# A change to a kernel

A Trainium2 kernel in raw Bass. Each change is traced through the code before it is run; then its result is given, and at the end why.

## The inputs

From the reference program:

~~~python
kernel_name = 'mk_adj_resnorm_d1_adj_256_233329'
_drawn_inputs = setup_inputs
def setup_inputs(seed: int = 0):
    np.random.seed(seed)
    _w = jnp.asarray
    def _rec_inputs():
        import jax
        import jax.numpy as jnp
        _gk = jax.random.key(seed)
        x = -0.0005207 + 1.001 * jax.random.normal(jax.random.fold_in(_gk, 1), (8, 2048, 256), jnp.float32)
        _a = jax.random.bernoulli(jax.random.fold_in(_gk, 2), 0.0078125, (8, 2048, 2048))
        _a = jnp.logical_or(_a, jnp.swapaxes(_a, -1, -2))
        _a = jnp.logical_or(_a, jnp.eye(2048, dtype=bool))
        _af = _a.astype(jnp.float32)
        _af = _af * jax.random.uniform(jax.random.fold_in(_gk, 3), (8, 2048, 2048), jnp.float32, 0.05, 1)
        adj = _af
        return x, adj
    x, adj = _rec_inputs()
    def _L0_gnn_setup():
        import math
        import jax, jax.numpy as jnp
        import numpy as np
        HIDDEN = 256
        HEADS = 8
        HEAD_DIM = HIDDEN // HEADS
        key = jax.random.key(seed)
        ks = jax.random.split(key, 8)
        b, n = (2, 4096)
        node_state = jax.random.normal(ks[0], (b, n, HIDDEN), dtype=jnp.float32)
        adjacency = jax.random.uniform(ks[1], (b, n, n), dtype=jnp.float32)
        s = 1.0 / math.sqrt(HIDDEN)
        Wq = jax.random.uniform(ks[2], (HIDDEN, HIDDEN), jnp.float32, -s, s)
        Wk = jax.random.uniform(ks[3], (HIDDEN, HIDDEN), jnp.float32, -s, s)
        Wv = jax.random.uniform(ks[4], (HIDDEN, HIDDEN), jnp.float32, -s, s)
        Wo = jax.random.uniform(ks[5], (HIDDEN, HIDDEN), jnp.float32, -s, s)
        bo = jax.random.uniform(ks[6], (HIDDEN,), jnp.float32, -s, s)
        return {'node_state': node_state, 'adjacency': adjacency, 'Wq': Wq, 'Wk': Wk, 'Wv': Wv, 'Wo': Wo, 'bo': bo}
    _L0_gnn_all = _L0_gnn_setup()
    _L0_gnn_in = {k: v for k, v in _L0_gnn_all.items() if k in ('Wq', 'Wk', 'Wv', 'Wo', 'bo', )}
    del _L0_gnn_all
    return {
        "x": x,
        "adj": adj,
        "L0_gnn_Wq": _L0_gnn_in["Wq"],
        "L0_gnn_Wk": _L0_gnn_in["Wk"],
        "L0_gnn_Wv": _L0_gnn_in["Wv"],
        "L0_gnn_Wo": _L0_gnn_in["Wo"],
        "L0_gnn_bo": _L0_gnn_in["bo"],
    }
def setup_inputs(seed=0):
    import zlib
    import numpy as np
    out = dict(_drawn_inputs(seed))
    spreads = {}
    factors = {}
    for name, (base, spread) in spreads.items():
        noise = np.random.default_rng([zlib.crc32(name.encode()), seed]).standard_normal(out[name].shape)
        drawn = base * np.exp(spread * noise) if base else spread * noise
        out[name] = jnp.asarray(drawn.astype(out[name].dtype))
    for name, factor in factors.items():
        out[name] = (out[name] * factor).astype(out[name].dtype)
    return out
~~~

## The kernel

This version passes the check below. Parts that the changes do not touch are left out, as marked.

~~~python
from contextlib import ExitStack
import concourse.bass as bass
from concourse import mybir
P = 128
F32 = mybir.dt.float32
F16 = mybir.dt.float16
ALU = mybir.AluOpType
ACT = mybir.ActivationFunctionType
AX_X = mybir.AxisListType.X
B, N, D, H = 8, 2048, 256, 8
HD = D // H
QC = 512
NC = N // QC
QT = QC // P
KT = N // P
HG = H // 4
NPASS = NC * HG
NU = NPASS * KT
DT = D // P
SCALE = float(HD) ** -0.5
ADJ_EPS = 1e-6
LN_EPS = 1e-5
KROWS = 3 * HD
SROWS = KROWS + 2
RING = 4
MAXP = 4 * QT * (N // 512)
MAX_STEPS = 12
LOOK = 2
def aux_items(j, u, skip_next):
    c, g = divmod(j, HG)
    items = []
    if j >= 1 and u == 1:
        items.append(("den_t", j - 1))
    if j >= 1 and u == 3:
        items.append(("rden", j - 1))
    if j >= 2 and g == 0 and 5 <= u < 5 + QT:
        items.append(("proj", c - 1, u - 5))
    if u % 2 == 0 and not (skip_next and c == NC - 1):
        items.append(("adj_t", c + 1, g * (KT // 2) + u // 2))
    if not (skip_next and j == NPASS - 1):
        items += [("max", j + 1, p) for p in range(MAXP) if p * MAX_STEPS // MAXP == u]
        if u == MAX_STEPS:
            items.append(("max_t", j + 1))
    return items
def tail_items():
    return [("den_t", NPASS - 1), ("rden", NPASS - 1)] + [("proj", NC - 1, t) for t in range(QT)]
def prologue_items():
    return ([("adj_t", 0, kt) for kt in range(KT)] + [("max", 0, p) for p in range(MAXP)]
            + [("max_t", 0)])
def attention_layer(nc, x, adj, wq, wk, wv, wo, bo, out):
    ctx = ExitStack()
    with ctx:
        def sb(name, shape, dt):
            return ctx.enter_context(nc.sbuf_tensor(name, shape, dt))
        def sem(name):
            return ctx.enter_context(nc.semaphore(name))
        parts = nc.dram_tensor("qk_parts", [4, B * D, N], F16, kind="Internal").ap()
        QHI, QLO, KHI, KLO = range(4)
        v_rows = nc.dram_tensor("v_rows", [B * N, D], F32, kind="Internal").ap()
# ... lines 60 to 87 left out
        W = QT * D
# ... lines 89 to 94 left out
        ps = ctx.enter_context(nc.psum_tensor("ps", [P, 8, 512], F32))
# ... lines 96 to 99 left out
        def aux(n):
            return ps[:, 6 + n % 2, :]
# ... lines 102 to 107 left out
        v_ps = sem("v_ps"); v_done = sem("v_done")
        hi_stored = [sem("hi_stored0"), sem("hi_stored1")]
        lo_stored = [sem("lo_stored0"), sem("lo_stored1")]
        v_stored = [sem("v_stored0"), sem("v_stored1")]
# ... lines 112 to 119 left out
        mul_a = sem("mul_a"); mul_b = sem("mul_b")
        pv_done = sem("pv_done")
        evac = sem("evac")
# ... lines 123 to 134 left out
        NCH = B * NC
        block = ctx.enter_context(nc.Block())
        def batches(engine, body):
            with engine.Fori(0, B - 1) as b:
                body(b, False)
            body(B - 1, True)
        def chunk_rows(n):
            return bass.ds(n * QC, QC)
        def adj_slice(c, kt):
            return adjT[:, c % 2, kt, :].unsqueeze(1).to_broadcast([P, 2, QC])
        def consumed(item, b):
# ... lines 146 to 152 left out
            if kind == "den_t":
                return rcp_done, NPASS * b + k + 1
            if kind == "rden":
                return attn_done, NPASS * b + k + 1
            return y_done, (NC * b + k) * QT + item[2] + 1
        @block.sync
        def _(sp):
            for w, src in enumerate((wq, wk, wv, wo)):
                sp.dma_start(w_in[:, w], src.rearrange("(o p) d -> p o d", p=P)).then_inc(w_ready, 16)
            sp.dma_start(bo_b[:, :], bo.rearrange("(a d) -> a d", a=1).to_broadcast([P, D])).then_inc(bo_ready, 16)
            def load_x(n, s):
                sp.dma_start(x_in[:, s], x_rows[chunk_rows(n), :].rearrange("(t p) d -> p t d", p=P)
                             ).then_inc(x_ready[s], 16)
            load_x(0, 0)
            load_x(1, 1)
            def project_batch(b, last):
                for c in range(NC):
                    n, s = b * NC + c, c % 2
                    if not (last and c >= NC - 2):
                        sp.wait_ge(xT_ps, DT * (n + 1))
                        load_x(n + 2, s)
                    sp.wait_ge(hi_done, 4 * (n + 1))
                    sp.wait_ge(lo_done, 4 * (n + 1))
                    for which, st, stored in ((0, hi_st, hi_stored), (1, lo_st, lo_stored)):
                        for w in range(2):
                            dst = parts[2 * w + which, bass.ds(b * D, D), c * QC:(c + 1) * QC]
                            sp.dma_start(dst.rearrange("(m p) q -> p m q", p=P), st[:, s, 2 * w:2 * w + 2]
                                         ).then_inc(stored[s], 16)
                    sp.wait_ge(v_done, n + 1)
                    sp.dma_start(v_rows[chunk_rows(n), :].rearrange("(t p) d -> p t d", p=P), v_st[:, s]
                                 ).then_inc(v_stored[s], 16)
            batches(sp, project_batch)
            for s in range(2):
                sp.wait_ge(hi_stored[s], 32 * B * NC // 2)
                sp.wait_ge(lo_stored[s], 32 * B * NC // 2)
                sp.wait_ge(v_stored[s], 16 * B * NC // 2)
            def load_k(dst, b, g, ready):
                for row, part in ((0, KHI), (1, KHI), (2, KLO)):
                    src = parts[part, bass.ds(b * D + g * P, P), :].rearrange("(h d) t -> d h t", d=HD)
                    sp.dma_start(dst[row * HD:(row + 1) * HD], src).then_inc(ready, 16)
            def load_q(b, j):
                c, g = (j % NPASS) // HG, j % HG
                row0 = b * D + (j // NPASS * D + g * P)
                for row, part in ((0, QHI), (1, QLO), (2, QHI)):
                    src = parts[part, bass.ds(row0, P), c * QC:(c + 1) * QC]
                    sp.dma_start(qst[row * HD:(row + 1) * HD, j % 2], src.rearrange("(h d) t -> d h t", d=HD)
                                 ).then_inc(q_ready[j % 2], 16)
            def load_v(b, g):
                src = v_rows[bass.ds(b * N, N), g * P:(g + 1) * P]
                sp.dma_start(vmain[:, g], src.rearrange("(k p) f -> p k f", p=P)).then_inc(v_ready[g], 16)
# ... lines 203 to 209 left out
                    sp.dma_start(qst[KROWS + r:KROWS + r + 1, j % 2], mrow[:, r, :]
                                 ).then_inc(mrow_in[j % 2], 16)
            def store(b, c):
                sp.wait_ge(ln_done, NC * b + c + 1)
                sp.dma_start(out_rows[chunk_rows(NC * b + c), :].rearrange("(t p) d -> p t d", p=P), y[:, :, :]
                             ).then_inc(out_done, 16)
            load_k(kext, 0, 0, kext_ready)
            load_q(0, 0)
# ... lines 218 to 228 left out
            def attend_batch(b, last):
                U0 = NU * b
                for j in range(NPASS):
                    c, g = divmod(j, HG)
                    for u in range(KT):
                        step = g * KT + u
                        if j == 0 and u == 0:
                            sp.wait_ge(pv_done, U0 + RING)
                            load_k(kmain[:, 1], b, 1, k_ready[1])
                            load_v(b, 1)
                        if j == 1 and u == 0 and not last:
                            sp.wait_ge(max_mm, (NPASS * b + 2) * MAXP)
                            load_k(kext, b + 1, 0, kext_ready)
                        if j == NPASS - 1 and u == 0 and not last:
                            sp.wait_ge(pv_done, U0 + j * KT + RING)
                            load_k(kmain[:, 0], b + 1, 0, k_ready[0])
                            load_v(b + 1, 0)
                        if g == 1 and u == 0:
                            sp.wait_ge(y_done, QT * (NC * b + c))
                            sp.dma_start(xres[:, :, :], x_rows[chunk_rows(NC * b + c), :]
                                         .rearrange("(t p) d -> p t d", p=P)).then_inc(xres_in, 16)
                        if step % 4 == 0:
                            piece = step // 4 + 1
                            cc, k = c + 1 + piece // (KT // 2), piece % (KT // 2)
                            if not (last and cc >= NC):
                                sp.wait_ge(adjt_mm, (NC * b + cc) * KT + 2 * k - 2)
                                load_adj(NC * b + cc, k)
                        if u == MAX_STEPS and not (last and j == NPASS - 1):
                            place_maxima(b, j + 1)
                            if j == NPASS - 1:
                                sp.wait_ge(max_mm, (NPASS * (b + 1) + 1) * MAXP)
                                load_k(kext, b + 1, 1, kext_ready)
                        if g == 0 and j >= 2 and u == 13:
                            store(b, c - 1)
                        if u == KT - LOOK and not (last and j >= NPASS - 2):
                            sp.wait_ge(st_a, U0 + (j + 1) * KT)
                            load_q(b, j + 2)
                store(b, NC - 1)
            batches(sp, attend_batch)
            sp.wait_ge(out_done, 16 * B * NC)
        @block.tensor
        def _(pe):
            pe.wait_ge(const_ready, 4)
            pe.wait_ge(w_ready, 64)
            for w in range(4):
                for k in range(DT):
# ... lines 275 to 279 left out
            def project_batch(b, last):
                for c in range(NC):
                    n, s = b * NC + c, c % 2
                    pe.wait_ge(x_ready[s], 16 * (b * (NC // 2) + c // 2 + 1))
                    pe.wait_ge(xT_done, DT * n)
                    for k in range(DT):
                        for t in range(QT):
                            mm = nc.tensor.transpose(ps[:, k, t * P:(t + 1) * P],
                                                     x_in[:, s, t, k * P:(k + 1) * P], ident[:, :])
                        mm.then_inc(xT_ps, 1)
                    pe.wait_ge(xT_done, DT * (n + 1))
                    pe.wait_ge(lo_done, 4 * n)
                    for f in range(4):
                        for k in range(DT):
                            mm = nc.tensor.matmul(ps[:, 2 + f, :], wT[:, f // 2, k, (f % 2) * P:(f % 2 + 1) * P],
                                                  xT[:, s, k, :], start=(k == 0), stop=(k == DT - 1))
                        mm.then_inc(qk_ps, 1)
                    pe.wait_ge(v_done, n)
                    for t in range(QT):
                        for k in range(DT):
                            mm = nc.tensor.matmul(ps[:, 6 + t // 2, (t % 2) * D:(t % 2 + 1) * D],
                                                  xT[:, s, k, t * P:(t + 1) * P], wT[:, 2, k, :],
                                                  start=(k == 0), stop=(k == DT - 1))
                    mm.then_inc(v_ps, 1)
            batches(pe, project_batch)
            pe.wait_ge(xT_done, DT * B * NC)
            pe.wait_ge(lo_done, 4 * B * NC)
            pe.wait_ge(v_done, B * NC)
            def aux_item(item, n, b):
                kind, k = item[0], item[1]
                bank = aux(n)
                if kind == "max":
                    p = item[2]
                    h, t, kc = p // (QT * 4), p // 4 % QT, p % 4
                    kst = kext if k in (0, 1, NPASS) else kmain[:, k % HG]
                    if p == 0:
                        pe.wait_ge(q_ready[k % 2], 48 * (NPASS // 2 * b + k // 2 + 1))
                        if k in (0, 1, NPASS):
                            pe.wait_ge(kext_ready, 48 * (2 * b + (2 if k == NPASS else k) + 1))
                        else:
                            pe.wait_ge(k_ready[k % HG], 48 * (b + 1))
                    nc.tensor.matmul(bank, qst[0:KROWS, k % 2, h, t * P:(t + 1) * P],
                                     kst[0:KROWS, h, kc * 512:(kc + 1) * 512],
                                     start=True, stop=True).then_inc(max_mm, 1)
                elif kind == "max_t":
                    pe.wait_ge(m_ready, NPASS * b + k + 1)
                    nc.tensor.transpose(bank[0:4 * QT, 0:P], m16[:, :], ident[:, :]).then_inc(maxt_mm, 1)
                elif kind == "adj_t":
                    kt = item[2]
                    if kt % 2 == 0:
                        pe.wait_ge(adj_in[kt // 2 % 2], 16 * ((NC * b + k) * (KT // 4) + kt // 4 + 1))
                    for t in range(QT):
                        mm = nc.tensor.transpose(bank[:, t * P:(t + 1) * P],
                                                 adj_nat[:, kt // 2 % 2, t, (kt % 2) * P:(kt % 2 + 1) * P],
                                                 ident[:, :])
                    mm.then_inc(adjt_mm, 1)
                elif kind == "den_t":
                    pe.wait_ge(evac, NPASS * b + k + 1)
                    for t in range(QT):
                        mm = nc.tensor.transpose(bank[:, t * P:(t + 1) * P], den_s[:, t * P:(t + 1) * P],
                                                 ident[:, :])
                    mm.then_inc(dent_mm, 1)
                elif kind == "rden":
                    pe.wait_ge(rcp_done, NPASS * b + k + 1)
                    for t in range(QT):
                        mm = nc.tensor.matmul(bank[:, t * P:(t + 1) * P],
                                              rcp32[:, t].rearrange("p h r -> p (h r)"),
                                              ident[:, :], start=True, stop=True)
                    mm.then_inc(rden_mm, 1)
                else:
                    t = item[2]
                    if t == 0:
                        pe.wait_ge(attn_done, HG * (NC * b + k + 1))
                    for g in range(HG):
                        mm = nc.tensor.matmul(bank[:, 0:D], attnT[:, g, t * P:(t + 1) * P], wT[:, 3, g, :],
                                              start=(g == 0), stop=(g == HG - 1))
                    mm.then_inc(proj_mm, 1)
            def aux_run(items, n, done, b):
                for item in items:
                    if n >= 2:
                        s, value = consumed(done[n - 2], b)
                        pe.wait_ge(s, value)
                    aux_item(item, n, b)
                    done.append(item)
                    n += 1
                return n
            def scores(b, j, u, a):
                g = j % HG
                if u == 0 and not a:
                    pe.wait_ge(mrow_in[j % 2], 32 * (NPASS // 2 * b + j // 2 + 1))
                    if j in (0, 1, NPASS):
                        pe.wait_ge(k_ready[g], 48 * (b + 1 + j // NPASS))
                for i in range(2):
                    h = i if a else 2 + i
                    mm = nc.tensor.matmul((sc_a if a else sc_b)[:, i, :], kmain[:, g, h, u * P:(u + 1) * P],
                                          qst[:, j % 2, h, :], start=True, stop=True)
                mm.then_inc(st_a if a else st_b, 1)
            aux_run(prologue_items(), 0, [], 0)
            scores(0, 0, 0, False)
            scores(0, 0, 0, True)
            pe.wait_ge(exp_b, 1)
            scores(0, 0, 1, False)
            pe.wait_ge(mul_a, 1)
            scores(0, 0, 1, True)
            def attend_batch(b, last):
                pe.wait_ge(max_red, MAXP * (NPASS * b + 1))
                pe.wait_ge(maxt_cp, NPASS * b + 1)
                pe.wait_ge(adjt_cp, KT * (NC * b + 1))
                pe.wait_ge(y_done, QT * NC * b)
                n, done = 0, []
                for j in range(NPASS):
                    g = j % HG
                    for u in range(KT):
                        U = NU * b + KT * j + u
                        ahead = divmod(KT * j + u + LOOK, KT)
                        more = not (last and ahead[0] == NPASS)
                        if more:
                            pe.wait_ge(exp_b, U + LOOK)
                            scores(b, *ahead, False)
                        if u == 0:
                            if more:
                                pe.wait_ge(mul_a, U + LOOK)
                                scores(b, *ahead, True)
                            n = aux_run(aux_items(j, u, last), n, done, b)
                            pe.wait_ge(evac, NPASS * b + j)
                            if j < HG:
                                pe.wait_ge(v_ready[g], 16 * (b + 1))
                        pe.wait_ge(mul_a, U + 1)
                        pe.wait_ge(mul_b, U + 1)
                        for h in range(4):
                            w = (pa if h < 2 else pb)[:, u % RING, h % 2, :]
                            nc.tensor.matmul(pv_ps[h * HD:(h + 1) * HD, :], vmain[:, g, u, h * HD:(h + 1) * HD],
                                             w, start=(u == 0), stop=(u == KT - 1))
                        if u > 0 and more:
                            pe.wait_ge(mul_a, U + LOOK)
                            scores(b, *ahead, True)
                        for h in range(4):
                            w = (pa if h < 2 else pb)[:, u % RING, h % 2, :]
                            mm = nc.tensor.matmul(den_ps[h * HD:(h + 1) * HD, :], ones_v[:, :], w,
                                                  start=(u == 0), stop=(u == KT - 1))
                        mm.then_inc(pv_done, 1)
                        if u > 0:
                            n = aux_run(aux_items(j, u, last), n, done, b)
                n = aux_run(tail_items(), n, done, b)
            batches(pe, attend_batch)
        @block.scalar
        def _(act):
            for w in range(4):
                act.wait_ge(wT_ps, w + 1)
                nc.scalar.activation(wT[:, w].rearrange("p k d -> p (k d)"), ps[:, w, :], ACT.Copy
                                     ).then_inc(wT_done, 1)
            def project_batch(b, last):
                for c in range(NC):
                    n, s = b * NC + c, c % 2
                    for k in range(DT):
                        act.wait_ge(xT_ps, DT * n + k + 1)
                        if k == 0:
                            act.wait_ge(v_ps, n)
                        nc.scalar.activation(xT[:, s, k, :], ps[:, k, :], ACT.Copy).then_inc(xT_done, 1)
                    act.wait_ge(hi_stored[s], 32 * (b * (NC // 2) + c // 2))
                    for f in range(4):
                        act.wait_ge(qk_ps, 4 * n + f + 1)
                        nc.scalar.activation(hi_st[:, s, f, :], ps[:, 2 + f, :], ACT.Copy).then_inc(hi_done, 1)
            batches(act, project_batch)
            act.wait_ge(v_ps, B * NC)
            for s in range(2):
                act.wait_ge(hi_stored[s], 32 * B * NC // 2)
                act.wait_ge(lo_stored[s], 32 * B * NC // 2)
                act.wait_ge(v_stored[s], 16 * B * NC // 2)
            def adjacency_out(item, n, b):
                cc, kt = item[1], item[2]
                if kt == 0 and cc > 0:
                    act.wait_ge(mul_a, NU * b + HG * KT * (cc - 1))
                    act.wait_ge(mul_b, NU * b + HG * KT * (cc - 1))
                act.wait_ge(adjt_mm, (NC * b + cc) * KT + kt + 1)
                nc.scalar.activation(adjT[:, cc % 2, kt, :], aux(n), ACT.Copy, bias=ADJ_EPS).then_inc(adjt_cp, 1)
            def exps(b, j, u):
                U = NU * b + KT * j + u
                act.wait_ge(st_b, U + 1)
                act.wait_ge(pv_done, U + 1)
                nc.scalar.activation(pb[:, u % RING], sc_b, ACT.Exp, scale=SCALE).then_inc(exp_b, 1)
                act.wait_ge(st_a, U + 1)
                nc.scalar.activation(sc_a, sc_a, ACT.Exp, scale=SCALE).then_inc(exp_a, 1)
            def normalize(b, c):
                act.wait_ge(nmean_done, NC * b + c + 1)
                for t in range(QT):
                    last = nc.scalar.activation(y[:, t, :], y[:, t, :], ACT.Identity,
                                                scale=rstd[:, t:t + 1], bias=nmean[:, t:t + 1])
                last.then_inc(ln_done, 1)
            for n, item in enumerate(prologue_items()):
                if item[0] == "adj_t":
# ... lines 471 to 473 left out
            def attend_batch(b, last):
                n = 0
                for j in range(NPASS):
                    c, g = divmod(j, HG)
                    for u in range(KT):
                        U = NU * b + KT * j + u
                        ahead = divmod(KT * j + u + LOOK, KT)
                        if not (last and ahead[0] == NPASS):
                            exps(b, *ahead)
                        for item in aux_items(j, u, last):
                            if item[0] == "adj_t":
                                adjacency_out(item, n, b)
                            n += 1
                        if g == 0 and j >= 2 and u == 12:
                            normalize(b, c - 1)
                        if u == KT - 1:
                            act.wait_ge(pv_done, U + 1 + RING)
                            act.wait_ge(attn_done, NPASS * b + j)
                            nc.scalar.activation(den_s[:, :], den_ps, ACT.Copy)
                            nc.scalar.activation(pv_s[:, :], pv_ps, ACT.Copy).then_inc(evac, 1)
                normalize(b, NC - 1)
            batches(act, attend_batch)
        @block.vector
        def _(dve):
            nc.vector.memset(kmain[KROWS:SROWS], 1.0).then_inc(const_ready, 1)
            def project_batch(b, last):
                for c in range(NC):
                    n, s = b * NC + c, c % 2
                    stored = b * (NC // 2) + c // 2
                    dve.wait_ge(lo_stored[s], 32 * stored)
                    for f in range(4):
                        dve.wait_ge(hi_done, 4 * n + f + 1)
                        nc.vector.tensor_tensor(lo_st[:, s, f, :], ps[:, 2 + f, :], hi_st[:, s, f, :],
                                                ALU.subtract).then_inc(lo_done, 1)
                    dve.wait_ge(v_stored[s], 16 * stored)
                    dve.wait_ge(v_ps, n + 1)
                    nc.vector.tensor_copy(v_st[:, s].rearrange("p t d -> p (t d)"),
                                          ps[:, 6:8, :].rearrange("p a q -> p (a q)")).then_inc(v_done, 1)
            batches(dve, project_batch)
            def weights_a(b, j, u):
                U = NU * b + KT * j + u
                c, g = divmod(j, HG)
                if g == 0:
                    dve.wait_ge(adjt_cp, (NC * b + c) * KT + u + 1)
                dve.wait_ge(pv_done, U + 1)
                dve.wait_ge(exp_a, U + 1)
                nc.vector.tensor_tensor(pa[:, u % RING], sc_a, adj_slice(c, u), ALU.mult).then_inc(mul_a, 1)
            def aux_out(item, n, b):
                kind, k = item[0], item[1]
                bank = aux(n)
                J = NPASS * b + k
                C = NC * b + k
                if kind == "max":
                    p = item[2]
                    dve.wait_ge(max_mm, J * MAXP + p + 1)
                    nc.vector.tensor_reduce(mpart[:, p:p + 1], bank, AX_X, ALU.max).then_inc(max_red, 1)
                    if p == MAXP - 1:
                        dve.wait_ge(max_red, (J + 1) * MAXP)
                        dve.wait_ge(maxt_mm, J)
                        nc.vector.tensor_reduce(m16[:, :], mpart[:, :].rearrange("p (r k) -> p r k", k=4),
                                                AX_X, ALU.max).then_inc(m_ready, 1)
                elif kind == "max_t":
                    dve.wait_ge(maxt_mm, J + 1)
                    if not isinstance(b, int) or b > 0 or k > 0:
                        dve.wait_ge(mrow_in[(k - 1) % 2], 32 * (NPASS // 2 * b + (k - 1) // 2 + 1))
                    nc.vector.tensor_scalar(mrow[:, 0, :], bank[0:4 * QT, 0:P], -1.0, None, ALU.mult
                                            ).then_inc(mhi, 1)
                    dve.wait_ge(mhi, J + 1)
                    nc.vector.scalar_tensor_tensor(mrow[:, 1, :], bank[0:4 * QT, 0:P], -1.0, mrow[:, 0, :],
                                                   ALU.mult, ALU.subtract).then_inc(maxt_cp, 1)
                elif kind == "den_t":
                    dve.wait_ge(dent_mm, J + 1)
                    nc.vector.reciprocal(rcp[:, :, :], bank.rearrange("p (t h r) -> p t h r", t=QT, h=4)[:, :, :, 0]
                                         ).then_inc(rcp_one, 1)
                    dve.wait_ge(rcp_one, J + 1)
                    nc.vector.tensor_copy(rcp32[:, :, :, :], rcp[:, :, :].unsqueeze(3).to_broadcast([P, QT, 4, HD])
                                          ).then_inc(rcp_done, 1)
                elif kind == "rden":
                    dve.wait_ge(rden_mm, J + 1)
                    nc.vector.tensor_tensor(attnT[:, k % HG, :], bank, pv_s[:, :], ALU.mult
                                            ).then_inc(attn_done, 1)
                elif kind == "proj":
                    t = item[2]
                    if t == 0:
                        dve.wait_ge(xb_done, C + 1)
                        dve.wait_ge(out_done, 16 * C)
                    dve.wait_ge(proj_mm, QT * C + t + 1)
                    nc.vector.tensor_tensor(y[:, t, :], bank[:, 0:D], xres[:, t, :], ALU.add).then_inc(y_done, 1)
                    dve.wait_ge(y_done, QT * C + t + 1)
                    nc.vector.bn_stats(stats[:, t, :], y[:, t, :]).then_inc(st_done, 1)
                    if t == QT - 1:
                        dve.wait_ge(st_done, QT * (C + 1))
                        dve.wait_ge(nmean_done, C)
                        nc.vector.tensor_tensor(mv[:, 0, :], stats[:, :, 1], stats[:, :, 4], ALU.subtract)
                        nc.vector.tensor_tensor(mv[:, 1, :], stats[:, :, 1], stats[:, :, 4], ALU.add)
                        nc.vector.tensor_tensor(mv[:, 2, :], stats[:, :, 2], stats[:, :, 5], ALU.add
                                                ).then_inc(mv_one, 1)
                        dve.wait_ge(mv_one, C + 1)
                        nc.vector.scalar_tensor_tensor(mv[:, 3, :], mv[:, 0, :], 0.25, mv[:, 0, :], ALU.mult, ALU.mult)
                        nc.vector.tensor_scalar(mv[:, 4, :], mv[:, 1, :], -0.5, None, ALU.mult)
                        nc.vector.tensor_scalar(mv[:, 5, :], mv[:, 2, :], 1.0 / D, LN_EPS, ALU.mult, ALU.add
                                                ).then_inc(mv_two, 1)
                        dve.wait_ge(mv_two, C + 1)
                        nc.vector.tensor_tensor(mv[:, 6, :], mv[:, 3, :], mv[:, 5, :], ALU.add).then_inc(var_done, 1)
            for n, item in enumerate(prologue_items()):
                aux_out(item, n, 0)
            weights_a(0, 0, 0)
            def attend_batch(b, last):
                n = 0
                for j in range(NPASS):
                    for u in range(KT):
                        if not (last and j == NPASS - 1 and u == KT - 1):
                            weights_a(b, *divmod(KT * j + u + 1, KT))
                        for item in aux_items(j, u, last):
                            aux_out(item, n, b)
                            n += 1
                for item in tail_items():
                    aux_out(item, n, b)
                    n += 1
            batches(dve, attend_batch)
        @block.gpsimd
        def _(pool):
            nc.gpsimd.memset(ident[:, :], 0.0).then_inc(ident_zero, 1)
            nc.gpsimd.memset(ones_v[:, :], 1.0).then_inc(const_ready, 1)
            nc.gpsimd.memset(minus_half[:, :], -0.5).then_inc(const_ready, 1)
            pool.wait_ge(ident_zero, 1)
            nc.gpsimd.affine_select(out=ident[:, :], in_=ident[:, :], compare_op=ALU.not_equal, fill=1.0,
                                    base=0, pattern=[[-1, P]], channel_multiplier=1).then_inc(const_ready, 1)
            pool.wait_ge(bo_ready, 16)
            pool.wait_ge(const_ready, 4)
            def weights_b(b, j, u):
                U = NU * b + KT * j + u
                c, g = divmod(j, HG)
                if g == 0:
                    pool.wait_ge(adjt_cp, (NC * b + c) * KT + u + 1)
                pool.wait_ge(exp_b, U + 1)
                nc.gpsimd.tensor_tensor(pb[:, u % RING], pb[:, u % RING], adj_slice(c, u), ALU.mult
                                        ).then_inc(mul_b, 1)
            def add_bias(b, c):
                pool.wait_ge(xres_in, 16 * (NC * b + c + 1))
                nc.gpsimd.tensor_tensor(xres[:, :, :], xres[:, :, :],
                                        bo_b[:, :].unsqueeze(1).to_broadcast([P, QT, D]), ALU.add
                                        ).then_inc(xb_done, 1)
            def norm_scalars(b, c):
                C = NC * b + c
                pool.wait_ge(var_done, C + 1)
                pool.wait_ge(ln_done, C)
                nc.gpsimd.tensor_tensor(rstd[:, :], mv[:, 6, :], minus_half[:, :], ALU.pow).then_inc(rstd_done, 1)
                pool.wait_ge(rstd_done, C + 1)
                nc.gpsimd.tensor_tensor(nmean[:, :], mv[:, 4, :], rstd[:, :], ALU.mult
                                        ).then_inc(nmean_done, 1)
            pool.sem_inc(pv_done, RING)
            weights_b(0, 0, 0)
            def attend_batch(b, last):
                for j in range(NPASS):
                    c, g = divmod(j, HG)
                    for u in range(KT):
                        if not (last and j == NPASS - 1 and u == KT - 1):
                            weights_b(b, *divmod(KT * j + u + 1, KT))
                        if g == 1 and u == 8:
                            add_bias(b, c)
                        if g == 0 and j >= 2 and u == 10:
                            norm_scalars(b, c - 1)
                norm_scalars(b, NC - 1)
            batches(pool, attend_batch)
_INS = ["x", "adj", "L0_gnn_Wq", "L0_gnn_Wk", "L0_gnn_Wv", "L0_gnn_Wo", "L0_gnn_bo"]
def kernel(**inputs):
# ... lines 641 to 646 left out
    for name in _INS:
        a = _np.ascontiguousarray(inputs[name])
        arrays[f"in_{name}"] = a
        args.append(nc.dram_tensor(f"in_{name}", a.shape, _mybir.dt.from_np(a.dtype), kind="ExternalInput").ap())
    out = nc.dram_tensor("out", (B, N, D), F32, kind="ExternalOutput")
# ... lines 652 to 655 left out
~~~

## The check

Each version is built for the chip and then run in the instruction-level simulator with its race detector on. The run must end, and the outputs must be finite and agree with the reference within bounds. A version can fail by a data race, a semaphore race, a deadlock, NaN or inf, wrong values, a read of memory that it has not written, or a refusal by the build. The simulator fills memory that was never written with NaN and refuses most reads of bytes that still belong to an earlier tile. The race detector takes semaphore waits and drains, with what follows from them, as order. Queue order serves between TensorE's matmuls and transposes, except in the row-tile case below; on another engine it does not order a compute instruction's write after an earlier compute instruction's read, whatever the distance. It also counts as data races, when nothing orders them, two engines on one PSUM bank and 32-partition quadrant, reads included; two matmuls from different row tiles of one tiling mode into one bank and quadrant; and two Pool instructions in which different Q7 cores both read or both write the same 16 partitions, the cores being counted from each operand's start partition. A wait on an engine's compute instruction covers its earlier compute instructions. Most reads of SBUF or PSUM bytes last written under another tensor's name are refused, padding included.

## Change 1, to the kernel above

~~~diff
--- before.py
+++ after.py
@@ -25,6 +25,7 @@
 RING = 4
 MAXP = 4 * QT * (N // 512)
 MAX_STEPS = 12
+LEAD = 16
 LOOK = 2
 def aux_items(j, u, skip_next):
     c, g = divmod(j, HG)
@@ -153,10 +154,12 @@
             if kind == "den_t":
                 return rcp_done, NPASS * b + k + 1
             if kind == "rden":
-                return attn_done, NPASS * b + k + 1
-            return y_done, (NC * b + k) * QT + item[2] + 1
+                return attn_done, LEAD + NPASS * b + k + 1
+            return y_done, LEAD + (NC * b + k) * QT + item[2] + 1
         @block.sync
         def _(sp):
+            for done in (*hi_stored, *lo_stored, *v_stored, out_done):
+                sp.sem_inc(done, LEAD)
             for w, src in enumerate((wq, wk, wv, wo)):
                 sp.dma_start(w_in[:, w], src.rearrange("(o p) d -> p o d", p=P)).then_inc(w_ready, 16)
             sp.dma_start(bo_b[:, :], bo.rearrange("(a d) -> a d", a=1).to_broadcast([P, D])).then_inc(bo_ready, 16)
@@ -172,20 +175,20 @@
                         sp.wait_ge(xT_ps, DT * (n + 1))
                         load_x(n + 2, s)
                     sp.wait_ge(hi_done, 4 * (n + 1))
-                    sp.wait_ge(lo_done, 4 * (n + 1))
+                    sp.wait_ge(lo_done, LEAD + 4 * (n + 1))
                     for which, st, stored in ((0, hi_st, hi_stored), (1, lo_st, lo_stored)):
                         for w in range(2):
                             dst = parts[2 * w + which, bass.ds(b * D, D), c * QC:(c + 1) * QC]
                             sp.dma_start(dst.rearrange("(m p) q -> p m q", p=P), st[:, s, 2 * w:2 * w + 2]
                                          ).then_inc(stored[s], 16)
-                    sp.wait_ge(v_done, n + 1)
+                    sp.wait_ge(v_done, LEAD + n + 1)
                     sp.dma_start(v_rows[chunk_rows(n), :].rearrange("(t p) d -> p t d", p=P), v_st[:, s]
                                  ).then_inc(v_stored[s], 16)
             batches(sp, project_batch)
             for s in range(2):
-                sp.wait_ge(hi_stored[s], 32 * B * NC // 2)
-                sp.wait_ge(lo_stored[s], 32 * B * NC // 2)
-                sp.wait_ge(v_stored[s], 16 * B * NC // 2)
+                sp.wait_ge(hi_stored[s], LEAD + 32 * B * NC // 2)
+                sp.wait_ge(lo_stored[s], LEAD + 32 * B * NC // 2)
+                sp.wait_ge(v_stored[s], LEAD + 16 * B * NC // 2)
             def load_k(dst, b, g, ready):
                 for row, part in ((0, KHI), (1, KHI), (2, KLO)):
                     src = parts[part, bass.ds(b * D + g * P, P), :].rearrange("(h d) t -> d h t", d=HD)
@@ -210,7 +213,7 @@
                     sp.dma_start(qst[KROWS + r:KROWS + r + 1, j % 2], mrow[:, r, :]
                                  ).then_inc(mrow_in[j % 2], 16)
             def store(b, c):
-                sp.wait_ge(ln_done, NC * b + c + 1)
+                sp.wait_ge(ln_done, LEAD + NC * b + c + 1)
                 sp.dma_start(out_rows[chunk_rows(NC * b + c), :].rearrange("(t p) d -> p t d", p=P), y[:, :, :]
                              ).then_inc(out_done, 16)
             load_k(kext, 0, 0, kext_ready)
@@ -244,7 +247,7 @@
                             load_k(kmain[:, 0], b + 1, 0, k_ready[0])
                             load_v(b + 1, 0)
                         if g == 1 and u == 0:
-                            sp.wait_ge(y_done, QT * (NC * b + c))
+                            sp.wait_ge(y_done, LEAD + QT * (NC * b + c))
                             sp.dma_start(xres[:, :, :], x_rows[chunk_rows(NC * b + c), :]
                                          .rearrange("(t p) d -> p t d", p=P)).then_inc(xres_in, 16)
                         if step % 4 == 0:
@@ -265,9 +268,11 @@
                             load_q(b, j + 2)
                 store(b, NC - 1)
             batches(sp, attend_batch)
-            sp.wait_ge(out_done, 16 * B * NC)
+            sp.wait_ge(out_done, LEAD + 16 * B * NC)
         @block.tensor
         def _(pe):
+            for done in (v_ps, maxt_mm):
+                pe.sem_inc(done, LEAD)
             pe.wait_ge(const_ready, 4)
             pe.wait_ge(w_ready, 64)
             for w in range(4):
@@ -281,20 +286,20 @@
                 for c in range(NC):
                     n, s = b * NC + c, c % 2
                     pe.wait_ge(x_ready[s], 16 * (b * (NC // 2) + c // 2 + 1))
-                    pe.wait_ge(xT_done, DT * n)
+                    pe.wait_ge(xT_done, LEAD + DT * n)
                     for k in range(DT):
                         for t in range(QT):
                             mm = nc.tensor.transpose(ps[:, k, t * P:(t + 1) * P],
                                                      x_in[:, s, t, k * P:(k + 1) * P], ident[:, :])
                         mm.then_inc(xT_ps, 1)
-                    pe.wait_ge(xT_done, DT * (n + 1))
-                    pe.wait_ge(lo_done, 4 * n)
+                    pe.wait_ge(xT_done, LEAD + DT * (n + 1))
+                    pe.wait_ge(lo_done, LEAD + 4 * n)
                     for f in range(4):
                         for k in range(DT):
                             mm = nc.tensor.matmul(ps[:, 2 + f, :], wT[:, f // 2, k, (f % 2) * P:(f % 2 + 1) * P],
                                                   xT[:, s, k, :], start=(k == 0), stop=(k == DT - 1))
                         mm.then_inc(qk_ps, 1)
-                    pe.wait_ge(v_done, n)
+                    pe.wait_ge(v_done, LEAD + n)
                     for t in range(QT):
                         for k in range(DT):
                             mm = nc.tensor.matmul(ps[:, 6 + t // 2, (t % 2) * D:(t % 2 + 1) * D],
@@ -302,9 +307,9 @@
                                                   start=(k == 0), stop=(k == DT - 1))
                     mm.then_inc(v_ps, 1)
             batches(pe, project_batch)
-            pe.wait_ge(xT_done, DT * B * NC)
-            pe.wait_ge(lo_done, 4 * B * NC)
-            pe.wait_ge(v_done, B * NC)
+            pe.wait_ge(xT_done, LEAD + DT * B * NC)
+            pe.wait_ge(lo_done, LEAD + 4 * B * NC)
+            pe.wait_ge(v_done, LEAD + B * NC)
             def aux_item(item, n, b):
                 kind, k = item[0], item[1]
                 bank = aux(n)
@@ -334,7 +339,7 @@
                                                  ident[:, :])
                     mm.then_inc(adjt_mm, 1)
                 elif kind == "den_t":
-                    pe.wait_ge(evac, NPASS * b + k + 1)
+                    pe.wait_ge(evac, LEAD + NPASS * b + k + 1)
                     for t in range(QT):
                         mm = nc.tensor.transpose(bank[:, t * P:(t + 1) * P], den_s[:, t * P:(t + 1) * P],
                                                  ident[:, :])
@@ -349,7 +354,7 @@
                 else:
                     t = item[2]
                     if t == 0:
-                        pe.wait_ge(attn_done, HG * (NC * b + k + 1))
+                        pe.wait_ge(attn_done, LEAD + HG * (NC * b + k + 1))
                     for g in range(HG):
                         mm = nc.tensor.matmul(bank[:, 0:D], attnT[:, g, t * P:(t + 1) * P], wT[:, 3, g, :],
                                               start=(g == 0), stop=(g == HG - 1))
@@ -379,13 +384,13 @@
             scores(0, 0, 0, True)
             pe.wait_ge(exp_b, 1)
             scores(0, 0, 1, False)
-            pe.wait_ge(mul_a, 1)
+            pe.wait_ge(mul_a, LEAD + 1)
             scores(0, 0, 1, True)
             def attend_batch(b, last):
                 pe.wait_ge(max_red, MAXP * (NPASS * b + 1))
                 pe.wait_ge(maxt_cp, NPASS * b + 1)
                 pe.wait_ge(adjt_cp, KT * (NC * b + 1))
-                pe.wait_ge(y_done, QT * NC * b)
+                pe.wait_ge(y_done, LEAD + QT * NC * b)
                 n, done = 0, []
                 for j in range(NPASS):
                     g = j % HG
@@ -396,34 +401,40 @@
                         if more:
                             pe.wait_ge(exp_b, U + LOOK)
                             scores(b, *ahead, False)
+                        items = aux_items(j, u, last)
+                        cuts = [len(items) * i // 4 for i in range(5)]
                         if u == 0:
                             if more:
-                                pe.wait_ge(mul_a, U + LOOK)
+                                pe.wait_ge(mul_a, LEAD + U + LOOK)
                                 scores(b, *ahead, True)
-                            n = aux_run(aux_items(j, u, last), n, done, b)
-                            pe.wait_ge(evac, NPASS * b + j)
+                        n = aux_run(items[cuts[0]:cuts[1]], n, done, b)
+                        if u == 0:
+                            pe.wait_ge(evac, LEAD + NPASS * b + j)
                             if j < HG:
                                 pe.wait_ge(v_ready[g], 16 * (b + 1))
-                        pe.wait_ge(mul_a, U + 1)
-                        pe.wait_ge(mul_b, U + 1)
+                        pe.wait_ge(mul_a, LEAD + U + 1)
+                        pe.wait_ge(mul_b, LEAD + U + 1)
                         for h in range(4):
                             w = (pa if h < 2 else pb)[:, u % RING, h % 2, :]
                             nc.tensor.matmul(pv_ps[h * HD:(h + 1) * HD, :], vmain[:, g, u, h * HD:(h + 1) * HD],
                                              w, start=(u == 0), stop=(u == KT - 1))
+                        n = aux_run(items[cuts[1]:cuts[2]], n, done, b)
                         if u > 0 and more:
-                            pe.wait_ge(mul_a, U + LOOK)
+                            pe.wait_ge(mul_a, LEAD + U + LOOK)
                             scores(b, *ahead, True)
+                        n = aux_run(items[cuts[2]:cuts[3]], n, done, b)
                         for h in range(4):
                             w = (pa if h < 2 else pb)[:, u % RING, h % 2, :]
                             mm = nc.tensor.matmul(den_ps[h * HD:(h + 1) * HD, :], ones_v[:, :], w,
                                                   start=(u == 0), stop=(u == KT - 1))
                         mm.then_inc(pv_done, 1)
-                        if u > 0:
-                            n = aux_run(aux_items(j, u, last), n, done, b)
+                        n = aux_run(items[cuts[3]:cuts[4]], n, done, b)
                 n = aux_run(tail_items(), n, done, b)
             batches(pe, attend_batch)
         @block.scalar
         def _(act):
+            for done in (xT_done, evac, ln_done):
+                act.sem_inc(done, LEAD)
             for w in range(4):
                 act.wait_ge(wT_ps, w + 1)
                 nc.scalar.activation(wT[:, w].rearrange("p k d -> p (k d)"), ps[:, w, :], ACT.Copy
@@ -434,23 +445,23 @@
                     for k in range(DT):
                         act.wait_ge(xT_ps, DT * n + k + 1)
                         if k == 0:
-                            act.wait_ge(v_ps, n)
+                            act.wait_ge(v_ps, LEAD + n)
                         nc.scalar.activation(xT[:, s, k, :], ps[:, k, :], ACT.Copy).then_inc(xT_done, 1)
-                    act.wait_ge(hi_stored[s], 32 * (b * (NC // 2) + c // 2))
+                    act.wait_ge(hi_stored[s], LEAD + 32 * (b * (NC // 2) + c // 2))
                     for f in range(4):
                         act.wait_ge(qk_ps, 4 * n + f + 1)
                         nc.scalar.activation(hi_st[:, s, f, :], ps[:, 2 + f, :], ACT.Copy).then_inc(hi_done, 1)
             batches(act, project_batch)
-            act.wait_ge(v_ps, B * NC)
+            act.wait_ge(v_ps, LEAD + B * NC)
             for s in range(2):
-                act.wait_ge(hi_stored[s], 32 * B * NC // 2)
-                act.wait_ge(lo_stored[s], 32 * B * NC // 2)
-                act.wait_ge(v_stored[s], 16 * B * NC // 2)
+                act.wait_ge(hi_stored[s], LEAD + 32 * B * NC // 2)
+                act.wait_ge(lo_stored[s], LEAD + 32 * B * NC // 2)
+                act.wait_ge(v_stored[s], LEAD + 16 * B * NC // 2)
             def adjacency_out(item, n, b):
                 cc, kt = item[1], item[2]
                 if kt == 0 and cc > 0:
-                    act.wait_ge(mul_a, NU * b + HG * KT * (cc - 1))
-                    act.wait_ge(mul_b, NU * b + HG * KT * (cc - 1))
+                    act.wait_ge(mul_a, LEAD + NU * b + HG * KT * (cc - 1))
+                    act.wait_ge(mul_b, LEAD + NU * b + HG * KT * (cc - 1))
                 act.wait_ge(adjt_mm, (NC * b + cc) * KT + kt + 1)
                 nc.scalar.activation(adjT[:, cc % 2, kt, :], aux(n), ACT.Copy, bias=ADJ_EPS).then_inc(adjt_cp, 1)
             def exps(b, j, u):
@@ -461,7 +472,7 @@
                 act.wait_ge(st_a, U + 1)
                 nc.scalar.activation(sc_a, sc_a, ACT.Exp, scale=SCALE).then_inc(exp_a, 1)
             def normalize(b, c):
-                act.wait_ge(nmean_done, NC * b + c + 1)
+                act.wait_ge(nmean_done, LEAD + NC * b + c + 1)
                 for t in range(QT):
                     last = nc.scalar.activation(y[:, t, :], y[:, t, :], ACT.Identity,
                                                 scale=rstd[:, t:t + 1], bias=nmean[:, t:t + 1])
@@ -488,25 +499,27 @@
                             normalize(b, c - 1)
                         if u == KT - 1:
                             act.wait_ge(pv_done, U + 1 + RING)
-                            act.wait_ge(attn_done, NPASS * b + j)
+                            act.wait_ge(attn_done, LEAD + NPASS * b + j)
                             nc.scalar.activation(den_s[:, :], den_ps, ACT.Copy)
                             nc.scalar.activation(pv_s[:, :], pv_ps, ACT.Copy).then_inc(evac, 1)
                 normalize(b, NC - 1)
             batches(act, attend_batch)
         @block.vector
         def _(dve):
+            for done in (lo_done, v_done, mul_a, y_done, attn_done):
+                dve.sem_inc(done, LEAD)
             nc.vector.memset(kmain[KROWS:SROWS], 1.0).then_inc(const_ready, 1)
             def project_batch(b, last):
                 for c in range(NC):
                     n, s = b * NC + c, c % 2
                     stored = b * (NC // 2) + c // 2
-                    dve.wait_ge(lo_stored[s], 32 * stored)
+                    dve.wait_ge(lo_stored[s], LEAD + 32 * stored)
                     for f in range(4):
                         dve.wait_ge(hi_done, 4 * n + f + 1)
                         nc.vector.tensor_tensor(lo_st[:, s, f, :], ps[:, 2 + f, :], hi_st[:, s, f, :],
                                                 ALU.subtract).then_inc(lo_done, 1)
-                    dve.wait_ge(v_stored[s], 16 * stored)
-                    dve.wait_ge(v_ps, n + 1)
+                    dve.wait_ge(v_stored[s], LEAD + 16 * stored)
+                    dve.wait_ge(v_ps, LEAD + n + 1)
                     nc.vector.tensor_copy(v_st[:, s].rearrange("p t d -> p (t d)"),
                                           ps[:, 6:8, :].rearrange("p a q -> p (a q)")).then_inc(v_done, 1)
             batches(dve, project_batch)
@@ -529,11 +542,11 @@
                     nc.vector.tensor_reduce(mpart[:, p:p + 1], bank, AX_X, ALU.max).then_inc(max_red, 1)
                     if p == MAXP - 1:
                         dve.wait_ge(max_red, (J + 1) * MAXP)
-                        dve.wait_ge(maxt_mm, J)
+                        dve.wait_ge(maxt_mm, LEAD + J)
                         nc.vector.tensor_reduce(m16[:, :], mpart[:, :].rearrange("p (r k) -> p r k", k=4),
                                                 AX_X, ALU.max).then_inc(m_ready, 1)
                 elif kind == "max_t":
-                    dve.wait_ge(maxt_mm, J + 1)
+                    dve.wait_ge(maxt_mm, LEAD + J + 1)
                     if not isinstance(b, int) or b > 0 or k > 0:
                         dve.wait_ge(mrow_in[(k - 1) % 2], 32 * (NPASS // 2 * b + (k - 1) // 2 + 1))
                     nc.vector.tensor_scalar(mrow[:, 0, :], bank[0:4 * QT, 0:P], -1.0, None, ALU.mult
@@ -556,14 +569,14 @@
                     t = item[2]
                     if t == 0:
                         dve.wait_ge(xb_done, C + 1)
-                        dve.wait_ge(out_done, 16 * C)
+                        dve.wait_ge(out_done, LEAD + 16 * C)
                     dve.wait_ge(proj_mm, QT * C + t + 1)
                     nc.vector.tensor_tensor(y[:, t, :], bank[:, 0:D], xres[:, t, :], ALU.add).then_inc(y_done, 1)
-                    dve.wait_ge(y_done, QT * C + t + 1)
+                    dve.wait_ge(y_done, LEAD + QT * C + t + 1)
                     nc.vector.bn_stats(stats[:, t, :], y[:, t, :]).then_inc(st_done, 1)
                     if t == QT - 1:
                         dve.wait_ge(st_done, QT * (C + 1))
-                        dve.wait_ge(nmean_done, C)
+                        dve.wait_ge(nmean_done, LEAD + C)
                         nc.vector.tensor_tensor(mv[:, 0, :], stats[:, :, 1], stats[:, :, 4], ALU.subtract)
                         nc.vector.tensor_tensor(mv[:, 1, :], stats[:, :, 1], stats[:, :, 4], ALU.add)
                         nc.vector.tensor_tensor(mv[:, 2, :], stats[:, :, 2], stats[:, :, 5], ALU.add
@@ -593,6 +606,8 @@
             batches(dve, attend_batch)
         @block.gpsimd
         def _(pool):
+            for done in (mul_b, nmean_done):
+                pool.sem_inc(done, LEAD)
             nc.gpsimd.memset(ident[:, :], 0.0).then_inc(ident_zero, 1)
             nc.gpsimd.memset(ones_v[:, :], 1.0).then_inc(const_ready, 1)
             nc.gpsimd.memset(minus_half[:, :], -0.5).then_inc(const_ready, 1)
@@ -617,7 +632,7 @@
             def norm_scalars(b, c):
                 C = NC * b + c
                 pool.wait_ge(var_done, C + 1)
-                pool.wait_ge(ln_done, C)
+                pool.wait_ge(ln_done, LEAD + C)
                 nc.gpsimd.tensor_tensor(rstd[:, :], mv[:, 6, :], minus_half[:, :], ALU.pow).then_inc(rstd_done, 1)
                 pool.wait_ge(rstd_done, C + 1)
                 nc.gpsimd.tensor_tensor(nmean[:, :], mv[:, 4, :], rstd[:, :], ALU.mult
~~~

### Trace

1. The hunks in order.
 - `LEAD = 16`: a new constant.
 - `consumed`: the rden and proj targets gain LEAD (attn_done, y_done).
 - sync: `sem_inc(done, LEAD)` on hi_stored, lo_stored, v_stored and out_done; waits on these and on lo_done, v_done, ln_done, y_done are shifted.
 - tensor: `sem_inc` on v_ps and maxt_mm; waits on xT_done, lo_done, v_done, evac, attn_done, mul_a, mul_b, y_done are shifted.
 - tensor `attend_batch`: `items` is cut into quarters by `cuts`, run before PV, after PV, after scores A and after the den matmuls. It touches aux banks 6 and 7 and the `done` order.
 - scalar: `sem_inc` on xT_done, evac, ln_done; waits shifted.
 - vector: `sem_inc` on lo_done, v_done, mul_a, y_done, attn_done; waits shifted.
 - gpsimd: `sem_inc` on mul_b, nmean_done; ln_done wait shifted.

2. Is any printed wait on a led semaphore left unshifted? By name:
 - hi_stored: act per chunk, act final, sp final, all shifted. lo_stored: dve, act, sp. v_stored: dve, act, sp. out_done: dve proj, sp end.
 - v_ps: act `LEAD + n`, act final, dve `LEAD + n + 1`. maxt_mm: both dve waits.
 - xT_done: three pe waits. evac: den_t and u == 0. ln_done: sp store, pool.
 - lo_done, v_done: sp and pe. mul_a: prologue, u == 0, PV, u > 0, adjacency_out. mul_b: PV and adjacency_out. nmean_done: act and dve. y_done: consumed, sp, pe, dve. attn_done: consumed, pe proj, act.
 All carry LEAD. `place_maxima`, `load_adj` and part of `consumed` are not fully printed, so nothing is claimed for them.

3. Can a `sem_inc` leave a wait ambiguous? For xT_done, the first PE wait `LEAD + DT * n` at n = 0 asks for 16, which only the sem_inc supplies; the next asks for 18, which needs 16 plus both copies. Each sem_inc precedes its own engine's increments in that engine's stream, and every shifted target needs the full 16 plus the old count. For DMA semaphores the Trainium skill's DMA page asks for 0 at first DMA use and waits in multiples of 16. The start is now 16, while targets such as 16 + 32k remain multiples of 16. On the printed waits the arithmetic is consistent; whether a checker objects to the nonzero start is not stated, and this stays a small doubt.

4. Does cutting the list change which bank an item gets? `n` still advances once per item in the same order, so `aux(n)` agrees among pe, act and dve. The number and order of aux items are unchanged; only their place among PV, scores A and den matmuls moves. Aux banks are 6 and 7, and `aux_run` still waits for item n-2 before reusing a bank.

5. Moved waits now matter: could an aux wait before scores A need something that follows scores A? Item sizes: MAXP = 4·4·4 = 64, with `p * 12 // 64 == u`. u = 0 gets p 0..5, u = 1 gets 6..10, u = 2 gets 11..15.

6. Trip b = 0, j = 0, u = 0: items are adj_t(1, 0) and six max, 7 in all; cuts 0, 1, 3, 5, 7. Scores A for U = 2 is issued before any item here, in the `u == 0` branch. ACT's `exps` for U = 2 needs st_a ≥ 3, which that gives, and pv_done ≥ 3, which the initial RING of 4 gives. ACT then reaches `adjacency_out`, so PE item 2, waiting on item 0, goes on. DVE runs weights_a(1) and then the max items. This trip closes.

7. Trip u = 1: no den_t as j = 0, and five max; cuts 0, 1, 2, 3, 5. Items 0 and 1 precede scores A for U = 3 and wait on the last two max items of u = 0. DVE reduces those after weights_a(1), which needs exp_a ≥ 2, available from earlier exps. `mul_a >= LEAD + 3` comes from weights_a(2), which needs exp_a ≥ 3; ACT has done exps(2). Scores A for U = 3 is issued and st_a reaches 4. ACT finishes exps(3). The trip completes.

8. Trip u = 2: items are adj_t(1, 1) and max 11..15, 6 in all; cuts = 0, 1, 3, 4, 6. PE order is: scores B for U = 4; item 0 (adj_t); PV; items 1 and 2 (max); only then `scores(b, *ahead, True)`, which raises st_a to 5.
 Item 2 first executes `pe.wait_ge(s, value)` for `done[n - 2]`, which is item 0, the adj_t of this same trip. The adj_t arm of `consumed` is not printed. The bank it frees is read by one instruction only, `nc.scalar.activation(adjT[...], aux(n), ...).then_inc(adjt_cp, 1)` on ACT, so a wait that protects the bank stands on that copy.

9. Where is ACT then? Its trip u = 2 runs `exps(b, *ahead)` with U = 4 before the loop that calls `adjacency_out`. `exps` does `act.wait_ge(st_b, 5)`, met by scores B; `pv_done >= 5`, met by RING 4 plus the increment on the den matmuls of U = 0; then `act.wait_ge(st_a, 5)`. The fifth st_a increment is the scores A for U = 4 that PE has not issued, since PE stands at item 2. The adjacency copy (adjt_cp 16 + 2 = 18) follows that wait in ACT's stream. PE waits for ACT's copy and ACT waits for PE's scores A: a cycle.

10. Can something else break it? adjt_cp is incremented only by `adjacency_out` in the printed code, in order, and 18 is exactly the copy that is stuck; the prologue gives 16 and u = 0 gives 17. st_a is incremented only by PE's scores. DVE and Pool do not increment either. In the version before, all six items came after scores A for u > 0, so ACT had st_a before the copy was needed. The cycle involves no timing choice.

11. Remaining places: the u = 0 reorder around `evac` in later passes and the tail items meet no earlier failure, because the stop is at the third trip of the first pass. The projection phase runs before it with consistent shifted counts (step 2). An access race before the stop is not visible: new positions only move PE instructions whose bank waits remain.

12. Ranking: the cycle of steps 8 and 9 holds on every schedule and comes at b = 0, j = 0, u = 2. The DMA semaphores' nonzero start is a far weaker concern. The forecast is that PE and ACT block each other for ever.

Verdict before the run: it deadlocks (chance of passing: 3 in 100).

### Result

The version deadlocked.

~~~text
DeadlockException: Deadlock detected!
simulate(): machine quiescent with 10 timeline(s) still parked — deadlock:
  Core 0: ACT waits for PE, PE waits for ACT.
  The program has branches, so an instruction said to be still to come may never run.
  Core 0: ACT is stuck at I-10635 (Activation, kernel.py:473): st_a (Sem134) is 4 and must be >= 5. PE I-1639 (Matmult, kernel.py:379) adds 1 on each pass of its loop, and PE is stuck in that loop at I-1767; 253 more instructions would add to it.
  Core 0: PE is stuck at I-1767 (Matmult, kernel.py:326): adjt_cp (Sem149) is 17 and must be >= 18. ACT I-10621 (Activation, kernel.py:466) adds 1 on each pass of its loop, and ACT is stuck in that loop at I-10635; 111 more instructions would add to it.
  Core 0: PL is stuck at I-17876 (TensorTensor, kernel.py:625): exp_b (Sem137) is 5 and must be >= 6. ACT I-10605 (Activation, kernel.py:471) adds 1 on each pass of its loop, and ACT is stuck in that loop at I-10635; 253 more instructions would add to it.
  Core 0: DVE is stuck at I-13063 (TensorReduce, kernel.py:542): max_mm (Sem142) is 76 and must be >= 77. PE I-1677 (Matmult, kernel.py:
~~~

## Trying a fix

Steps 8 and 9 found it: PE I-1767 holds item 2 at adjt_cp 17 of 18, while ACT I-10635 holds st_a at 4 of 5. At most two items may precede scores A, in every trip; clamping cuts[2] ensures that and keeps all four places.

~~~diff
--- before.py
+++ after.py
@@ -404,4 +404,5 @@
                         items = aux_items(j, u, last)
                         cuts = [len(items) * i // 4 for i in range(5)]
+                        cuts[2] = min(cuts[2], 2)
                         if u == 0:
                             if more:
~~~

The first two items of a trip wait only on earlier trips' items, whose copies need earlier scores A. Later items now follow this trip's scores A. Lists have at most 8 items, so cuts stay ordered, and item order and banks are unchanged. Remaining risk: a race or an unshifted wait in left-out lines that the deadlock hid; the printed counts agree, so a pass is likely. Chance of passing: 88 in 100.

The patched version passed the check.

The run confirms that the cycle is gone and no race shows on this schedule; no chip ran it. The clamp cures it, at u = 4, 6, 8, 10 too, but "At most two items may precede scores A, in every trip" is too strict: odd trips hold no adj_t. "keeps all four places" fails for the eight-item list at u = 6: cuts 0, 2, 2, 6, 8 give up its slot after PV. "wait only on earlier trips' items" holds for the bank waits in `aux_run`; an item also has waits of its own, such as `adj_in` for adj_t.

## Why change 1 failed

The deciding rule comes from the code: each engine meets its waits in program order, and a bank wait two items back can stand on an ACT copy that ACT issues only after the awaited scores A. In the kernel before the change, scores A preceded the aux items in each trip that issued scores. A chip would hang too; the Trainium skill's page on debugging hangs lists unsatisfiable semaphore waits as a cause.

The trace in hindsight. Steps 8 and 9 decided it. The adj_t arm of `consumed` was left out; step 8 inferred its wait from the bank's only reader, and the message confirms adjt_cp. Step 3 left a small doubt about DMA semaphores starting at 16. The patched version keeps LEAD, so this check accepts it; that settles nothing about the chip.

To carry over. When auxiliary work is moved ahead of an instruction that another engine awaits, check for each wait of each moved item whether it stands, directly or through a third engine, on work that the other engine issues only after that awaited instruction; run each kind of trip with its real item order and cut indices.
